# A change to a kernel

A Trainium2 kernel in raw Bass. Each change is traced through the code before it is run; then its result is given, and at the end why.

## The inputs

From the reference program:

~~~python
kernel_name = 'mk_gnn_preln_d4_gnn_r32_772ee2'
~~~

The reference program's inputs, by name, type and shape:

~~~text
x: float32 [3125, 96]
src: int32 [53125]
dst: int32 [53125]
edge_attr_4: float32 [53125, 4]
L0_gnn_W_in: float32 [96, 96]
L0_gnn_b_in: float32 [96]
L0_gnn_gcn_W: float32 [3, 96, 96]
L0_gnn_gcn_b: float32 [3, 96]
L0_gnn_W_out: float32 [96, 96]
L0_gnn_b_out: float32 [96]
L1_gnn_W_node: float32 [96, 96]
L1_gnn_b_node: float32 [96]
L1_gnn_g_node: float32 [96]
L1_gnn_beta_node: float32 [96]
L1_gnn_W_edge: float32 [4, 96]
L1_gnn_b_edge: float32 [96]
L1_gnn_g_edge: float32 [96]
L1_gnn_beta_edge: float32 [96]
L1_gnn_W_msg: float32 [288, 96]
L1_gnn_b_msg: float32 [96]
L1_gnn_g_msg: float32 [96]
L1_gnn_beta_msg: float32 [96]
L2_gnn_W: float32 [96, 96]
L2_gnn_att_src: float32 [96]
L2_gnn_att_dst: float32 [96]
L2_gnn_bias: float32 [96]
L3_gnn_Wl: float32 [96, 96]
L3_gnn_bl: float32 [96]
L3_gnn_Wr: float32 [96, 96]
L3_gnn_gamma: float32 [96]
L3_gnn_beta: float32 [96]
~~~

## The kernel

This version passes the check below. Parts that the changes do not touch are left out, as marked.

~~~python
import concourse.bass as bass
import numpy as np
from concourse import mybir
from contextlib import ExitStack
DT = mybir.dt
ALU = mybir.AluOpType
ACT = mybir.ActivationFunctionType
AX = mybir.AxisListType
N, E, D, DE = 3125, 53125, 96, 4
# ... lines 10 to 27 stand in the diff
LN_EPS = 1e-5
BN_EPS = 1e-5
LOGIT_BOUND = 40.0
# ... lines 31 to 33 left out
def build_program(nc, x, dst_tiles, src_tiles, dst_lanes, dst_runs, src_runs, edge_attr_T, weights_T,
                  weights_msg_edge, edge_W, edge_cols, bias_rows, out):
    fp32, fp16, bf16, i32, i16, u32 = DT.float32, DT.float16, DT.bfloat16, DT.int32, DT.int16, DT.uint32
    ctx = ExitStack()
    with ctx:
        def sb(name, shape, dt):
            return ctx.enter_context(nc.sbuf_tensor(name, shape, dt))
        def sem(name):
            return ctx.enter_context(nc.semaphore(name))
        def carver(region):
            at = [0]
            def take(lanes, words):
                piece = region[0:lanes, at[0]:at[0] + words]
                at[0] += words
                assert at[0] <= region.shape[1], at[0]
                return piece
            return take
        P_dram = nc.dram_tensor("src_part", [N, D], fp32).ap()
        Q_dram = nc.dram_tensor("dst_part", [N, D], fp32).ap()
        F_dram = nc.dram_tensor("dst_part_at_first_edge", [E, D], fp32).ap()
        S_dram = nc.dram_tensor("running_sums", [E, D], fp32).ap()
        F_runs = F_dram.rearrange("(p j) c -> p j c", p=P)
        S_runs = S_dram.rearrange("(p j) c -> p j c", p=P)
        CT = sb("counts_T", [P, B, NPAD], fp16)
        CT_words = CT[:, :, :].rearrange("p b n -> p (b n)").bitcast(fp32)
        NWORDS = B * NPAD // 2
# ... lines 60 to 72 stand in the diff
        upto_pos = sb("edges_upto", [P, 2, B], fp32)
        dinv = sb("dinv", [P, B], fp32)
        lnm = sb("lnm", [P, B], fp32)
        lnv = sb("lnv", [P, B], fp32)
        row_of = sb("row_of", [P, 2, B], i32)
        bn_rows = sb("bn_rows", [P, 2, D], fp32)
# ... lines 79 to 85 stand in the diff
        cols = take(RR, 3 * RC).rearrange("p (r c) -> p r c", r=3)
        e_dst = take(RR, RC * P).bitcast(i32)
        e_src = take(RR, RC * P).bitcast(i32)
        f_q, f_r = take(RR, RC * P), take(RR, RC * P)
        sel = take(RR, RC * S // 2).bitcast(fp16).rearrange("p (c s) -> p c s", c=RC)
        sel_a = take(RR, S // 2).bitcast(fp16)
        tq = take(RR, 4 * RC * P // 2 ).bitcast(fp16).rearrange("p (q c i) -> p q c i", q=4, c=RC)
# ... lines 93 to 104 stand in the diff
        run_ring = take(P, 2 * T).bitcast(i32).rearrange("p (r t) -> p r t", r=2)
# ... lines 106 to 117 stand in the diff
        RE = take(D, 2 * G * P).rearrange("p (s w) -> p s w", s=2)
        squares = take(P, G * P)
        SO, Dr = (take(P, 2 * G * D).rearrange("p (s k c) -> p s k c", s=2, k=G) for _ in range(2))
        same = take(P, T)
# ... lines 122 to 135 left out
        take = carver(AR)
        HS = take(P, B * (D + 1)).rearrange("p (b c) -> p b c", b=B)
# ... lines 138 to 150 left out
        H = AR[0:P, 0:2400].rearrange("p (b c) -> p b c", c=D)
        SPL = AR[0:P, 2400:4800].bitcast(fp16).rearrange("p (s b c) -> p s b c", s=2, c=D)
        take = carver(AR[:, 4800:6000])
        top_spread = take(P, P)
# ... lines 155 to 160 stand in the diff
        PS = ctx.enter_context(nc.psum_tensor("PS", [128, 4096], fp32))
        PT = [PS[:, 1024 * k:1024 * k + 640].rearrange("p (k c) -> p k c", c=128) for k in range(2)]
        PO = [PS[:, 2048 + 1024 * k:2048 + 1024 * k + 640].rearrange("p (k c) -> p k c", c=128) for k in range(2)]
# ... lines 164 to 170 stand in the diff
        att_w = sem("att_w")
        ends_ready, ends_psum = sem("ends_ready"), sem("ends_psum")
        att_added, att_bounded = sem("att_added"), sem("att_bounded")
        max_step, acc_T, diag_ready, row_psum = (
            sem("max_step"), sem("acc_T"), sem("diag_ready"), sem("row_psum"))
        att_cols, bend_done, exp_done, w_done, att_psum = (
            sem("att_cols"), sem("bend_done"), sem("exp_done"), sem("w_done"), sem("att_psum"))
# ... lines 178 to 185 stand in the diff
        ld_d = [sem(f"ld_d{k}") for k in range(2)]
        st_s = [sem(f"st_s{k}") for k in range(2)]
        rows_here = [sem(f"rows_here{k}") for k in range(4)]
        pq_ready, p_stored, q_stored, q_first, d_scattered = (
            sem("pq_ready"), sem("p_stored"), sem("q_stored"), sem("q_first"), sem("d_scattered"))
        pre_psum, pre_relu, src_in, z_ready, q_step, s_step, y_done, sq_done, sq_summed, rpart_psum = (
            sem("pre_psum"), sem("pre_relu"), sem("src_in"), sem("z_ready"), sem("q_step"), sem("s_step"), sem("y_done"),
# ... lines 193 to 195 left out
        def reach(eng, s, v):
            if not isinstance(v, int) or v > 0:
                eng.wait_ge(s, v)
# ... lines 199 to 208 left out
        def before(it, c, end=NCH):
            return not isinstance(it, int) or 4 * it + c < end
        def src_blocks(eng, body, last=True):
            for i in range(5):
                body(i, i)
            with eng.Fori(0, (B - 5) // 10 - (not last)) as it:
                for j in range(5, 15):
                    body(it * 10 + j, j % 10)
            if not last:
# ... lines 218 to 232 stand in the diff
        split_ready, agg_psum, agg_sbuf = sem("split_ready"), sem("agg_psum"), sem("agg_sbuf")
        var_ready, std_ready = sem("var_ready"), sem("std_ready")
        y_ready, bn_sum = sem("y_ready"), sem("bn_sum")
        tb_ones = sem("tb_ones")
        out_ready, stored = sem("out_ready"), sem("stored")
        block = ctx.enter_context(nc.Block())
        @block.sync
        def _(sp):
# ... lines 241 to 246 left out
            for k in range(8):
                sp.dma_start(WT[0:D, k, :], weights_T[k]).then_inc(ld_w, 16)
            sp.dma_start(WT[D:D + 1, :, :], bias_rows[0:8].rearrange("(o k) c -> o k c", o=1)).then_inc(ld_w, 16)
            sp.wait_ge(runs_below, 1)
            sp.dma_start(X[:, :, :], x.rearrange("(b p) c -> p b c", p=P)).then_inc(ld_x, 16)
            for k, row in enumerate((11, 12, 13, 4)):
# ... lines 253 to 267 stand in the diff
            sp.dma_start(WT[D:D + 1, 0:3, :], bias_rows[8:11].rearrange("(o k) c -> o k c", o=1)).then_inc(ld_w, 16)
            for k in range(4):
                sp.dma_start(ROWS[:, k, :], bias_rows[14 + k:15 + k, :].to_broadcast([P, D])).then_inc(ld_p, 16)
# ... lines 271 to 275 left out
            def load_idx(it, c):
                slot, used = ring(it, c, 4)
# ... lines 278 to 286 left out
            def load_attr_and_dst(it, c):
                slot, i = c % 2, it * 4 + c
# ... lines 289 to 315 left out
            for k in range(2):
                sp.dma_start(ROWS[:, k, :], bias_rows[21 + k:22 + k, :].to_broadcast([P, D])).then_inc(ld_p, 16)
            for g in range(NG):
                sp.wait_ge(out_ready, g + 1)
                sp.dma_start(out.rearrange("(b p) c -> p b c", p=P)[:, G * g:G * g + G, :], X[:, G * g:G * g + G, :]
                             ).then_inc(stored, 16)
# ... lines 322 to 328 stand in the diff
                      allow_small_or_imprecise_dtypes=True).then_inc(pool_consts, 1)
# ... lines 330 to 344 stand in the diff
                    if n >= 2:
                        pool.wait_ge(runs_counted, n - 1)
                    pool.indirect_dma_start(out=run_ring[:, n % 2, :], out_offset=None, in_=dst_runs,
                                            in_offset=bass.IndirectOffsetOnAxis(ap=row_of[:, q, b:b + 1].bitcast(u32), axis=0)
                                            ).then_inc(run_rows_here[n % 2], 16)
            pool.wait_ge(pq_ready, 1)
            pool.wait_ge(d_zero, 16 * NCH)
            for b in range(B):
                pool.indirect_dma_start(out=F_dram, out_offset=bass.IndirectOffsetOnAxis(ap=row_of[:, 0, b:b + 1].bitcast(u32), axis=0),
                                        in_=H[:, b, :], in_offset=None, bounds_check=E - 1, oob_is_err=False
                                        ).then_inc(d_scattered, 16)
            pool.wait_ge(q_stored, 16)
            pool.wait_ge(q_step, 1)
            pool.indirect_dma_start(out=QB[:, 0, 0, :], out_offset=None, in_=Q_dram,
                                    in_offset=bass.IndirectOffsetOnAxis(ap=dst_first[:, :].bitcast(u32), axis=0)).then_inc(q_first, 16)
# ... lines 360 to 389 left out
        def _(dve):
            chain = [0]
            def link(ins):
                chain[0] += 1
                ins.then_inc(dve_chain, 1)
                dve.wait_ge(dve_chain, chain[0])
            def floor_div(out, in_, d):
                link(dve.tensor_scalar(out, in_, 1.0 / d, 0.5 / d - 0.5, ALU.mult, ALU.add))
                link(dve.tensor_scalar(out, out, ROUND, ROUND, ALU.add, ALU.subtract))
            r_w0, r_w1, r_d, r_z, r_cum, r_o, r_next, r_v = (rows[:, k, :] for k in range(8))
            dve.wait_ge(ld_rows, 32)
            floor_div(r_w0, rows_i[:, 0, :], W)
            floor_div(r_w1, rows_i[:, 1, :], W)
# ... lines 403 to 409 stand in the diff
            link(dve.tensor_copy(r_next[:, 0:T - 1], r_o[:, 1:T]))
            dve.tensor_tensor(r_v, r_w0, r_o, ALU.subtract).then_inc(step_rows, 1)
# ... lines 412 to 434 left out
            HALF = S // 2
            dve.wait_ge(step_tables, 1)
            for h in range(2):
                s = slice(h * HALF, (h + 1) * HALF)
                ps = [PS[0:P, (4 * h + q) * 512:(4 * h + q) * 512 + HALF] for q in range(4)]
                link(dve.tensor_copy(keyL[:, s], ps[0]))
# ... lines 441 to 487 stand in the diff
            def over_blocks(v, nb=B):
                return v.unsqueeze(2).to_broadcast([P, nb, D])
            def over_nodes(v, nb=B):
                return v.to_broadcast([P, nb, D])
            def rsqrt(v):
                n_chain[0] += 1
                dve.wait_ge(std_ready, n_chain[0])
                link(dve.reciprocal(v, v))
# ... lines 496 to 539 left out
            def split(scale, scaled_first):
                reach(dve, agg_psum, len(PB) * n_split[0])
                n_split[0] += 1
                for k in range(len(PB)):
# ... lines 544 to 546 left out
                    dve.scalar_tensor_tensor(SPL[:, 1, bl, :], v, scale, SPL[:, 0, bl, :], ALU.mult, ALU.subtract
                                             ).then_inc(split_ready, 1)
            def summed_products(use):
                for k in range(len(PB)):
                    bl, nb = blocks_of(k)
                    dve.wait_ge(prod_psum, n_prod[0] + 1)
# ... lines 553 to 576 stand in the diff
            layer_norm()
            def to_h(bl, ps, g):
# ... lines 579 to 583 left out
            for l in range(3):
# ... lines 585 to 588 left out
                def conv(k, bl, nb, ps):
# ... lines 590 to 595 left out
                    else:
                        link(ins)
# ... lines 598 to 609 stand in the diff
            n_bn = [0]
            def sum_nodes(v, row):
                dve.tensor_reduce(row, v.rearrange("p b c -> p c b"), AX.X, ALU.add).then_inc(y_ready, 1)
                n_bn[0] += 1
                dve.wait_ge(bn_sum, n_bn[0])
            def batch_norm(v, square, gamma, beta, use, then=None):
                mean, scale = bn_rows[:, 0:1, :], bn_rows[:, 1:2, :]
# ... lines 617 to 861 left out
            batch_norm(H, Y, ROWS[:, 0:1, :], ROWS[:, 1:2, :],
                       use=lambda bl: dve.scalar_tensor_tensor(X[:, bl, :], H[:, bl, :], 0.0, X[:, bl, :], ALU.max, ALU.add
                                                               ).then_inc(out_ready, 1))
# ... lines 865 to 871 stand in the diff
                                     start=True, stop=True)
            last.then_inc(step_cols, 1)
            pe.wait_ge(tile_tables, 1)
            HALF = S // 2
            for h in range(2):
                for q in range(4):
                    for c in range(RC):
                        last = pe.matmul(PS[0:P, (4 * h + q) * 512:(4 * h + q) * 512 + HALF], tq[:, q, c, :],
                                         sel[:, c, h * HALF:(h + 1) * HALF], start=(c == 0), stop=(c == RC - 1))
            last.then_inc(step_tables, 1)
            pe.wait_ge(runs_below, 1)
            pe.wait_ge(step_tables_used, 1)
            for q in range(2):
                for b in range(B):
# ... lines 886 to 913 stand in the diff
                pe.wait_ge(prod_used, n_prod[0]) if n_prod[0] else None
                for g in range(NG):
# ... lines 916 to 920 left out
                    for k in range(G):
                        last = pe.transpose(PT[n_t[0] % 2][0:D, k, 0:P], H[:, g * G + k, :], ident[:, :])
# ... lines 923 to 925 left out
            def products(w, rows_in, more=None):
                for g in range(NG):
                    if n_prod[0] >= 2:
                        pe.wait_ge(prod_used, n_prod[0] - 1)
                    for k in range(G):
                        n0 = (g * G + k) * P
                        last = pe.matmul(PO[n_prod[0] % 2][0:P, k, 0:D], TB[0:rows_in, n0:n0 + P], WT[0:rows_in, w, :],
                                         start=True, stop=True)
                        if more is not None:
# ... lines 935 to 941 stand in the diff
                    n0, nn = PB[k]
                    for s in range(2):
                        last = pe.matmul(PS[0:D, 512 * (k % 4):512 * (k % 4) + nn],
                                         SPL[:, s, b, :] if isinstance(b, int) else SPL[:, s, bass.ds(b, 1), :].rearrange("p o c -> p (o c)"),
                                         CT[:, b, n0:n0 + nn] if isinstance(b, int) else CT[:, bass.ds(b, 1), n0:n0 + nn].rearrange("p o n -> p (o n)"),
                                         start=first and s == 0, stop=final and s == 1)
                    return last
                def product(k):
                    n0, nn = PB[k]
                    pe.wait_ge(agg_sbuf, done + k + 1)
                    reach(pe, prod_used, n_prod[0] - 1)
                    for c in range(nn // P):
                        last = pe.matmul(PO[n_prod[0] % 2][0:P, c, 0:D], TB[0:D, n0 + c * P:n0 + (c + 1) * P], WT[0:D, w, :],
                                         start=True, stop=True)
                    last.then_inc(prod_psum, 1)
# ... lines 957 to 981 stand in the diff
            for l in range(3):
                pe.wait_ge(top_ready, l + 1)
# ... lines 984 to 992 stand in the diff
            products(6, D)
            products(5, D + 1)
# ... lines 995 to 1002 left out
            def pre(it, c):
# ... lines 1004 to 1006 left out
                for k in range(G):
                    last = pe.matmul(psE[:, k, :], eW[:, :], ea[:, slot, k * P:(k + 1) * P], start=True, stop=True)
                last.then_inc(pre_psum, 1)
            def edge_step(it, c):
# ... lines 1011 to 1013 left out
                for k in range(G):
                    last = pe.matmul(psR[c % 2][:, k, :], RE[:, c % 2, k * P:(k + 1) * P], W3[:, :], start=True, stop=True)
# ... lines 1016 to 1054 left out
            for k, (n0, nn) in enumerate(DST):
                nc_ = nn // P
                reach(pe, ox_ready, k - 1)
                def weighted(i, slot):
# ... lines 1059 to 1064 left out
                    for c in range(nc_):
                        last = pe.matmul(PSO[k % 2][:, c, 0:D + 1], att[:, slot % 5, c * P:(c + 1) * P],
# ... lines 1067 to 1071 left out
                for c in range(nc_):
                    last = pe.matmul(PSO[k % 2][:, c, 0:D + 1], att[:, (B - 1) % 5, c * P:(c + 1) * P], HS[:, B - 1, :],
# ... lines 1074 to 1080 left out
        def _(act):
            n_t, n_prod, n_agg, n_var = [0], [0], [0], [0]
            def root(v):
                n_var[0] += 1
                act.wait_ge(var_ready, n_var[0])
                act.activation(v, v, ACT.Sqrt).then_inc(std_ready, 1)
            def transposes():
                if n_prod[0]:
                    act.wait_ge(prod_psum, n_prod[0])
                for g in range(NG):
                    act.wait_ge(hT_psum, n_t[0] + 1)
                    act.activation(TB[0:D, g * G * P:(g + 1) * G * P].rearrange("p (k n) -> p k n", k=G),
                                   PT[n_t[0] % 2][0:D, :, 0:P], ACT.Copy).then_inc(hT_sbuf, 1)
# ... lines 1094 to 1155 stand in the diff
            ones_row()
# ... lines 1157 to 1164 stand in the diff
            root(lnv[:, :])
            transposes()
# ... lines 1167 to 1230 left out
    zeros = np.zeros(D, np.float32)
# ... lines 1232 to 1234 left out
    rows = [i["L0_gnn_b_in"], zeros, zeros, zeros, i["L0_gnn_b_out"], i["L1_gnn_b_node"], zeros, i["L1_gnn_b_msg"],
            zeros, i["L3_gnn_bl"], zeros, *i[gcn + "b"],
            *(i["L1_gnn_" + k] for k in ("g_node", "beta_node", "g_msg", "beta_msg")),
            *(i["L2_gnn_" + k] for k in ("att_src", "att_dst", "bias")), i["L3_gnn_gamma"], i["L3_gnn_beta"]]
# ... lines 1239 to 1255 left out
~~~

## The check

Each version is built for the chip and then run in the instruction-level simulator with its race detector on. The run must end, and the outputs must be finite and agree with the reference within bounds. A version can fail by a data race, a semaphore race, a deadlock, NaN or inf, wrong values, a read of memory that it has not written, or a refusal by the build. The simulator fills memory that was never written with NaN and refuses most reads of bytes that still belong to an earlier tile.

## Change 1, to the kernel above

~~~diff
--- before.py
+++ after.py
@@ -10,18 +10,22 @@
 P = 125
 B = N // P
 T = E // P
-W = 10
+W = 20
 NWIN = -(-N // W)
-NPAD = NWIN * W
+NPAD = N + 1
 U = 8
 S = -(-(T + NWIN - 1) // U) * U
-RING = 4
-AHEAD = 3
-SPAD = S + AHEAD
+SLOTS = 6
+HOTS = 6
+PER_WAIT = 4
 RC, RR = 5, T // 5
 ROUND = 12582912.0
 G = 5
 NG = B // G
+ST = 500
+NST = -(-E // ST)
+UNITS = 3 * 7 * B
+STAT_AT = {i * UNITS // NST: i for i in range(NST)}
 PB = [(b * 500, min(500, N - b * 500)) for b in range(7)]
 DST = PB[-1:] + PB[:-1]
 NCH = T // G
@@ -60,13 +64,11 @@
         CT_own = [CT[:, :, :].rearrange("p b n -> p (b n)")[:, 0:(B - 1) * (NPAD + P)].rearrange("p (b w) -> p b w", b=B - 1)[:, :, 0:P],
                   CT[:, B - 1:B, (B - 1) * P:B * P]]
         SETUP = 12600
-        POOL_ZEROS, DVE_ZEROS = 5600, 4400
         X = sb("X", [P, B, D], fp32)
         AR = sb("arena", [128, 9125], fp32)
         ident = sb("ident", [P, P], fp32)
         identb = sb("identb", [P, P], bf16)
         ones = sb("ones", [P, P], fp32)
-        iota_w = sb("iota_w", [P, B * W], i16)
         WT = sb("weights", [D + 1, 8, D], fp32)
         ROWS = sb("node_row_params", [P, 4, D], fp32)
         node_id = sb("node_id", [P, B], fp32)
@@ -79,7 +81,7 @@
         W3 = sb("W3", [D, D], fp32)
         eW = sb("eW", [DE + 1, D], fp32)
         ecols = sb("ecols", [D, 6], fp32)
-        tcol = iota_w[0:D, :].bitcast(fp32)[:, 0:D + 1]
+        esum = sb("esum", [D, 2, NST], fp32)
         take = carver(CT_words[:, NWORDS - SETUP:NWORDS])
         rows = take(1, 8 * T).rearrange("p (r t) -> p r t", r=8)
         rows_i = take(1, 2 * T).bitcast(i32).rearrange("p (r t) -> p r t", r=2)
@@ -93,12 +95,13 @@
         wrow = take(P, S)
         trow = take(P, S)
         take = carver(AR)
-        keyL = take(P, SPAD)
-        keyR = take(P, SPAD)
+        keyL = take(P, S)
+        keyR = take(P, S)
         onehotL = take(P, U * 64).bitcast(bf16).rearrange("p (r k) -> p r k", r=U)[:, :, 0:P]
-        dist = take(P, U * 64).bitcast(bf16).rearrange("p (r k) -> p r k", r=U)[:, :, 0:P]
-        onehotR = take(P, 4 * B * W // 2).bitcast(fp16).rearrange("p (r k) -> p r k", r=4)
-        win_addr = take(1, S).bitcast(i32)
+        onehotR = take(P, U * B * W // 2).bitcast(fp16).rearrange("p (r k) -> p r k", r=U)
+        slot_at = take(1, S).bitcast(i32)
+        slot_wait = take(1, S // PER_WAIT).bitcast(i32)
+        steps_upto = take(1, 2 * P).bitcast(i32)
         iota_s = take(P, S // 2).bitcast(i16)
         below_words = take(P, 3126)
         below = below_words.bitcast(bf16).rearrange("p (q n) -> p q n", q=2)
@@ -106,12 +109,11 @@
         node_edge, counted = take(P, 2 * B), take(P, 2 * B)
         run_last = take(P, 1).bitcast(i32)
         ones_b = take(P, 1).bitcast(bf16)[:, 0:1]
-        zeros = take(P, G * D)
-        esum = take(D, 2 * NCH).rearrange("p (q i) -> p q i", q=2)
-        take = carver(below_words)
-        attr = take(DE + 1, G * P)
-        feat = take(D, G * P)
-        feat_sq = take(D, G * P)
+        zeros = below_words[:, 0:G * D]
+        wlast, wdiv = below_words[0:1, 0:S], below_words[0:1, S:2 * S]
+        wsign = [below_words[0:P, 2 * S:3 * S], below_words[0:P, 4 * S:5 * S]]
+        iota_w = below_words[:, 3 * S:3 * S + B * W // 2].bitcast(i16)
+        upto_col = counted[:, 2 * B - 2:2 * B]
         iota_n = X[:, :, :].rearrange("p b c -> p (b c)").bitcast(i16)[:, 0:3126]
         take = carver(AR)
         ea = take(DE + 1, 2 * G * P).rearrange("p (s w) -> p s w", s=2)
@@ -155,6 +157,9 @@
         maxima = take(P, len(PB))
         top, half_scale, unscale = take(P, 1), take(P, 1), take(P, 1)
         dinv_unscaled = take(P, B)
+        spare = take(P, 2 * ST)
+        attr = spare[0:DE + 1, :].rearrange("p (s w) -> p s w", s=2)
+        tcol = spare[0:D, 0:D + 1]
         Y = AR[0:P, 2400:4800].rearrange("p (b c) -> p b c", c=D)
         TB = AR[0:D + 1, 6000:9125]
         TMP = [AR[0:P, 6000 + n0:6000 + n0 + nn // P * D].rearrange("p (b c) -> p b c", c=D) for n0, nn in PB]
@@ -164,7 +169,8 @@
         psR = [PS[0:P, 1024 * k:1024 * k + 640].rearrange("p (k c) -> p k c", c=128)[:, :, 0:D] for k in (1, 2)]
         psE = PT[0][0:D, :, 0:P]
         msg_sq = PS[0:P, 3072:3072 + G * D]
-        psF = PS[0:D, 2048:2688].rearrange("p (k c) -> p k c", c=128)[:, :, 0:P]
+        psF = [PS[0:D, 512 * k:512 * k + ST] for k in (5, 7)]
+        slots = [PS[0:P, 512 * k:512 * k + B * W] for k in range(SLOTS)]
         PSA = PS[0:P, 1024:1536].rearrange("p (c n) -> p c n", c=4)
         att_rows = [[PS[0:P, 512 * (3 + 2 * k + r):512 * (3 + 2 * k + r) + 512] for r in range(2)] for k in range(2)]
         PSO = [PS[0:P, 512 * k:512 * k + 512].rearrange("p (c n) -> p c n", c=4) for k in range(2)]
@@ -178,8 +184,9 @@
         turns = sem("turns")
         ox_ready, tanh_done = sem("ox_ready"), sem("tanh_done")
         d_zero, zeros_set = sem("d_zero"), sem("zeros_set")
-        attr_ones, ld_attr, sq_read, sq_total = sem("attr_ones"), sem("ld_attr"), sem("sq_read"), sem("sq_total")
-        ea_ones, stat_pre, feat_free, stat_sums = sem("ea_ones"), sem("stat_pre"), sem("feat_free"), sem("stat_sums")
+        attr_ones, sq_read, sq_total = sem("attr_ones"), sem("sq_read"), sem("sq_total")
+        ld_attr = [sem(f"ld_attr{k}") for k in range(2)]
+        ea_ones, stat_pre, feat_here, stat_sums = sem("ea_ones"), sem("stat_pre"), sem("feat_here"), sem("stat_sums")
         edge_shift, edge_const, edge_const_psum, ld_e = sem("edge_shift"), sem("edge_const"), sem("edge_const_psum"), sem("ld_e")
         ld_ea = [sem(f"ld_ea{k}") for k in range(2)]
         ld_idx = [sem(f"ld_idx{k}") for k in range(4)]
@@ -218,15 +225,15 @@
                 for i in range(B - 10, B - 1):
                     body(i, i % 10)
         ld_edges, ld_rows, ld_w, ld_x, ld_p = sem("ld_edges"), sem("ld_rows"), sem("ld_w"), sem("ld_x"), sem("ld_p")
-        pool_consts, counts_zero = sem("pool_consts"), sem("counts_zero")
+        pool_consts = sem("pool_consts")
         dve_chain = sem("dve_chain")
         step_rows, step_cols, tile_tables, step_tables, step_tables_used = (
             sem("step_rows"), sem("step_cols"), sem("tile_tables"), sem("step_tables"), sem("step_tables_used"))
         runs_below, runs_below_sum, run_rows_known, runs_counted = (
             sem("runs_below"), sem("runs_below_sum"), sem("run_rows_known"), sem("runs_counted"))
         run_rows_here = [sem(f"run_rows_here{k}") for k in range(2)]
-        left_dist, left_hot = sem("left_dist"), sem("left_hot")
-        onehots, step_counts, counts_added = sem("onehots"), sem("step_counts"), sem("counts_added")
+        upto_cols, win_tables, win_iota, hots_zero = sem("upto_cols"), sem("win_tables"), sem("win_iota"), sem("hots_zero")
+        onehots, step_counts, window_out, slot_free = sem("onehots"), sem("step_counts"), sem("window_out"), sem("slot_free")
         h_ready, hT_psum, hT_sbuf = sem("h_ready"), sem("hT_psum"), sem("hT_sbuf")
         prod_psum, prod_used = sem("prod_psum"), sem("prod_used")
         top_ready = sem("top_ready")
@@ -253,15 +260,15 @@
                 sp.dma_start(ROWS[:, k, :], bias_rows[row:row + 1, :].to_broadcast([P, D])).then_inc(ld_p, 16)
             for dram, tile in ((edge_W, eW[:, :]), (edge_cols, ecols[:, 0:2]), (weights_msg_edge, W3[:, :])):
                 sp.dma_start(tile, dram).then_inc(ld_e, 16)
+            sp.wait_ge(zeros_set, 1)
+            for i in range(NCH):
+                reach(sp, d_zero, 16 * (i - 7))
+                sp.dma_start(F_runs[:, i * G:i * G + G, :], zeros.rearrange("p (k c) -> p k c", k=G)).then_inc(d_zero, 16)
             sp.wait_ge(attr_ones, 1)
-            sp.wait_ge(zeros_set, 1)
-            def load_attr(i):
-                sp.dma_start(attr[0:DE, :], edge_attr_T[:, bass.ds(i * (G * P), G * P)]).then_inc(ld_attr, 16)
-                sp.dma_start(F_runs[:, bass.ds(i * G, G), :], zeros.rearrange("p (k c) -> p k c", k=G)).then_inc(d_zero, 16)
-            load_attr(0)
-            with sp.Fori(1, NCH) as i:
-                sp.wait_ge(stat_pre, i)
-                load_attr(i)
+            for i in range(NST):
+                n = min(ST, E - i * ST)
+                reach(sp, stat_pre, i - 1)
+                sp.dma_start(attr[0:DE, i % 2, 0:n], edge_attr_T[:, i * ST:i * ST + n]).then_inc(ld_attr[i % 2], 16)
             sp.wait_ge(layer_done, 1)
             for k in range(3):
                 sp.dma_start(WT[0:D, k, :], weights_T[8 + k]).then_inc(ld_w, 16)
@@ -322,7 +329,6 @@
             sp.wait_ge(stored, 16 * NG)
         @block.gpsimd
         def _(pool):
-            pool.iota(iota_w[:, :], pattern=[[1, B * W]], base=0, channel_multiplier=0).then_inc(pool_consts, 1)
             pool.iota(iota_s, pattern=[[1, S]], base=0, channel_multiplier=0).then_inc(pool_consts, 1)
             pool.iota(iota_n, pattern=[[1, 3126]], base=0, channel_multiplier=0).then_inc(pool_consts, 1)
             pool.iota(node_id[:, :], pattern=[[P, B]], base=0, channel_multiplier=1,
@@ -330,15 +336,18 @@
             pool.memset(ident[:, :], 0.0).then_inc(pool_consts, 1)
             pool.memset(ones[:, :], 1.0).then_inc(pool_consts, 1)
             pool.memset(ones_b, 1.0).then_inc(pool_consts, 1)
-            pool.wait_ge(pool_consts, 7)
+            pool.wait_ge(pool_consts, 6)
             pool.affine_select(out=ident[:, :], in_=ident[:, :], compare_op=ALU.not_equal, fill=1.0,
                                base=0, pattern=[[-1, P]], channel_multiplier=1).then_inc(pool_consts, 1)
-            pool.wait_ge(pool_consts, 8)
+            pool.wait_ge(pool_consts, 7)
             pool.tensor_copy(identb[:, :], ident[:, :]).then_inc(pool_consts, 1)
-            pool.memset(CT_words[:, 0:NWORDS - SETUP], 0.0).then_inc(counts_zero, 1)
+            pool.memset(onehotL[:, 0, :], 0.0).then_inc(hots_zero, 1)
+            pool.memset(onehotR[:, 0, :], 0.0).then_inc(hots_zero, 1)
+            pool.wait_ge(runs_below_sum, 1)
+            pool.iota(iota_w, pattern=[[1, B * W]], base=0, channel_multiplier=0).then_inc(win_iota, 1)
+            pool.wait_ge(run_rows_known, 1)
+            pool.wait_ge(win_tables, 2)
             pool.memset(zeros, 0.0).then_inc(zeros_set, 1)
-            pool.wait_ge(run_rows_known, 1)
-            pool.memset(CT_words[:, NWORDS - SETUP:NWORDS - SETUP + POOL_ZEROS], 0.0).then_inc(counts_zero, 1)
             for q in range(2):
                 for b in range(B):
                     n = q * B + b
@@ -403,7 +412,7 @@
             link(dve.tensor_tensor(r_d, r_w1, r_w0, ALU.subtract))
             link(dve.memset(r_z, 0.0))
             link(dve.tensor_tensor_scan(r_cum, r_d, r_z, 0.0, ALU.add, ALU.add))
-            dve.wait_ge(pool_consts, 9)
+            dve.wait_ge(pool_consts, 8)
             link(dve.tensor_tensor(r_o, r_cum, r_d, ALU.subtract))
             link(dve.tensor_tensor(r_o, r_o, iota_s[0:1, 0:T], ALU.add))
             link(dve.memset(r_next, 30000.0))
@@ -441,47 +450,36 @@
                 link(dve.tensor_tensor(wrow[:, s], ps[3], iota_s[:, s], ALU.add))
                 link(dve.tensor_tensor(trow[:, s], ps[1], wrow[:, s], ALU.subtract))
                 link(dve.scalar_tensor_tensor(keyR[:, s], trow[:, s], float(B * W), ps[2], ALU.mult, ALU.add))
-            link(dve.memset(keyL[:, S:SPAD], -1.0))
-            link(dve.memset(keyR[:, S:SPAD], -1.0))
-            dve.tensor_scalar(win_addr, wrow[0:1, :], float(NWIN - 1), None, ALU.min).then_inc(step_tables_used, 1)
-            dve.wait_ge(step_tables_used, 1)
+            dve.engine_nop().then_inc(step_tables_used, 1)
             dve.wait_ge(runs_below_sum, 1)
             link(dve.tensor_scalar(upto_pos[:, :, :], PS[0:P, 0:2 * B].rearrange("p (q b) -> p q b", q=2), float(P - 1), None, ALU.min))
             link(dve.tensor_scalar(node_edge[:, 0:B], node_id[:, :], 0.5, None, ALU.add))
             link(dve.tensor_scalar(node_edge[:, B:2 * B], node_id[:, :], 0.5, None, ALU.subtract))
             dve.tensor_copy(row_of[:, :, :], upto_pos[:, :, :]).then_inc(run_rows_known, 1)
-            dve.memset(CT_words[:, NWORDS - DVE_ZEROS:NWORDS], 0.0).then_inc(counts_zero, 1)
-            dve.memset(attr, 1.0).then_inc(attr_ones, 1)
-            dve.engine_nop().then_inc(feat_free, 1)
-            dve.wait_ge(counts_zero, 4)
-            def onehot(slot, n):
-                dve.tensor_scalar(onehotR[:, slot, :], iota_w[:, :], keyR[:, bass.ds(n, 1)], None, ALU.is_equal).then_inc(onehots, 1)
-            for n in range(AHEAD):
-                onehot(n, n)
-            dve.engine_nop().then_inc(counts_added, RING)
-            def count_adds(first, steps):
-                _, win = nc.values_load_multi_w_load_instructions(
-                    win_addr[0:1, bass.ds(first, steps)], engines=[mybir.EngineType.DVE], min_val=0, max_val=NWIN - 1,
-                    skip_runtime_bounds_check_because="a sorted list's windows, clamped to the last")
-                for j in range(steps):
-                    if (j + AHEAD) % U == U - 1:
-                        dve.tensor_scalar(onehotL[:, U - 1, :], iota_w[:, 0:P], keyL[:, bass.ds(first + (j + AHEAD), 1)], None, ALU.is_equal)
-                    onehot((j + AHEAD) % 4, first + (j + AHEAD))
-                    dve.wait_ge(step_counts, first + (j + 1))
-                    dve.wait_ge(counts_added, first + (j + RING))
-                    window = CT[:, :, bass.ds(win[j] * W, W)]
-                    dve.tensor_tensor(window, window, PS[0:P, 512 * (j % RING):512 * (j % RING) + B * W].rearrange("p (b w) -> p b w", b=B),
-                                      ALU.add).then_inc(counts_added, 1)
-            with dve.Fori(0, S // (2 * U)) as it:
-                count_adds(it * (2 * U), 2 * U)
-            if S % (2 * U):
-                count_adds(S - U, U)
+            dve.wait_ge(run_rows_known, 1)
+            link(dve.tensor_scalar(wlast, wrow[0:1, :], float(NWIN - 1), None, ALU.min))
+            floor_div(wdiv, wlast, SLOTS)
+            link(dve.scalar_tensor_tensor(wdiv, wdiv, -float(SLOTS), wlast, ALU.mult, ALU.add))
+            link(dve.tensor_scalar(slot_at, wdiv, 512.0, None, ALU.mult))
+            link(dve.tensor_scalar(slot_wait, wlast.rearrange("p (g j) -> p g j", j=PER_WAIT)[:, :, PER_WAIT - 1], 1.0, None, ALU.add))
+            dve.engine_nop().then_inc(win_tables, 1)
+            dve.wait_ge(step_counts, 1 + U)
+            dve.tensor_scalar(steps_upto, PS[0:1, 7 * 512:7 * 512 + 2 * P], 0.5, 0.5 * S + (1.0 + U), ALU.mult, ALU.add).then_inc(win_tables, 1)
+            dve.wait_ge(win_iota, 1)
+            dve.wait_ge(slot_free, SLOTS)
+            with dve.Fori(0, S // U) as it:
+                for j in range(U):
+                    s = it * U + j
+                    dve.wait_ge(step_counts, it * U + (j + 2))
+                    dve.tensor_scalar(onehotL[:, j, :], iota_w[:, 0:P], keyL[:, bass.ds(s, 1)], None, ALU.is_equal)
+                    dve.tensor_scalar(onehotR[:, j, :], iota_w[:, :], keyR[:, bass.ds(s, 1)], None, ALU.is_equal).then_inc(onehots, 1)
             dve.wait_ge(runs_counted, 2 * B)
             link(dve.tensor_scalar(counted, counted, 0.5, 0.5 * T, ALU.mult, ALU.add))
             link(dve.scalar_tensor_tensor(upto_pos[:, :, :], upto_pos[:, :, :], float(T),
                                           counted.rearrange("p (q b) -> p q b", q=2), ALU.mult, ALU.add))
             link(dve.tensor_tensor(deg[:, :], upto_pos[:, 0, :], upto_pos[:, 1, :], ALU.subtract))
-            dve.wait_ge(counts_added, S + RING)
+            dve.wait_ge(window_out, NWIN)
+            dve.memset(attr, 1.0).then_inc(attr_ones, 1)
             for own in CT_own:
                 link(dve.tensor_tensor(own, own, identb[:, :].unsqueeze(1).to_broadcast([P, own.shape[1], P]), ALU.add))
             n_prod, n_chain = [0], [0]
@@ -553,24 +551,6 @@
                     use(k, bl, nb, PO[n_prod[0] % 2][0:P, 0:nb, 0:D])
                     n_prod[0] += 1
                 dve.wait_ge(prod_used, n_prod[0])
-            s_ = lambda k: ecols[:, k:k + 1]
-            dve.wait_ge(stat_sums, NCH)
-            dve.wait_ge(ld_e, 48)
-            link(dve.tensor_reduce(ecols[:, 3:5], esum, AX.X, ALU.add))
-            link(dve.tensor_scalar(ecols[:, 3:5], ecols[:, 3:5], 1.0 / E, None, ALU.mult))
-            link(dve.tensor_tensor(s_(5), s_(3), s_(2), ALU.add))
-            link(dve.tensor_tensor(s_(5), s_(5), s_(5), ALU.mult))
-            link(dve.tensor_tensor(s_(4), s_(4), s_(5), ALU.subtract))
-            dve.tensor_scalar(s_(4), s_(4), 0.0, BN_EPS, ALU.max, ALU.add).then_inc(var_ready, 1)
-            rsqrt(s_(4))
-            link(dve.tensor_tensor(s_(4), s_(4), s_(0), ALU.mult))
-            link(dve.tensor_tensor(s_(5), s_(3), s_(4), ALU.mult))
-            link(dve.memset(tcol, 0.0))
-            dve.tensor_tensor(tcol[:, D:D + 1], s_(1), s_(5), ALU.subtract).then_inc(edge_const, 1)
-            dve.wait_ge(edge_const_psum, 1)
-            dve.wait_ge(ld_w, 144)
-            link(dve.tensor_scalar(W3[:, :], W3[:, :], s_(4), None, ALU.mult))
-            link(dve.tensor_tensor(WT[D:D + 1, 7, :], WT[D:D + 1, 7, :], PS[D:D + 1, 0:D], ALU.add))
             dve.tensor_scalar(dinv[:, :], deg[:, :], 1.0, None, ALU.add).then_inc(var_ready, 1)
             rsqrt(dinv[:, :])
             dve.wait_ge(ld_x, 16)
@@ -598,12 +578,30 @@
                     if l < 2:
                         scaled(k)
                 summed_products(conv)
+            s_ = lambda k: ecols[:, k:k + 1]
+            dve.wait_ge(stat_sums, NST)
+            dve.wait_ge(ld_e, 48)
+            link(dve.tensor_reduce(ecols[:, 3:5], esum[:, :, :], AX.X, ALU.add))
+            link(dve.tensor_scalar(ecols[:, 3:5], ecols[:, 3:5], 1.0 / E, None, ALU.mult))
+            link(dve.tensor_tensor(s_(5), s_(3), s_(2), ALU.add))
+            link(dve.tensor_tensor(s_(5), s_(5), s_(5), ALU.mult))
+            link(dve.tensor_tensor(s_(4), s_(4), s_(5), ALU.subtract))
+            dve.tensor_scalar(s_(4), s_(4), 0.0, BN_EPS, ALU.max, ALU.add).then_inc(var_ready, 1)
+            rsqrt(s_(4))
+            link(dve.tensor_tensor(s_(4), s_(4), s_(0), ALU.mult))
+            link(dve.tensor_tensor(s_(5), s_(3), s_(4), ALU.mult))
+            link(dve.memset(tcol, 0.0))
+            dve.tensor_tensor(tcol[:, D:D + 1], s_(1), s_(5), ALU.subtract).then_inc(edge_const, 1)
             def to_x(bl, ps, g):
                 dve.tensor_tensor(X[:, bl, :], ps, X[:, bl, :], ALU.add).then_inc(prod_used, 1)
                 dve.wait_ge(prod_used, n_prod[0] + 1)
                 deviations(bl, G)
             products(to_x)
             dve.engine_nop().then_inc(layer_done, 1)
+            dve.wait_ge(edge_const_psum, 1)
+            dve.wait_ge(ld_w, 144)
+            link(dve.tensor_scalar(W3[:, :], W3[:, :], s_(4), None, ALU.mult))
+            link(dve.tensor_tensor(WT[D:D + 1, 7, :], WT[D:D + 1, 7, :], PS[D:D + 1, 0:D], ALU.add))
             layer_norm(known=True)
             def relu_to_y(bl, ps, g):
                 dve.tensor_scalar(Y[:, bl, :], ps, 0.0, None, ALU.max).then_inc(prod_used, 1)
@@ -865,7 +863,7 @@
         @block.tensor
         def _(pe):
             pe.wait_ge(step_rows, 1)
-            pe.wait_ge(pool_consts, 9)
+            pe.wait_ge(pool_consts, 8)
             for k, r in enumerate((5, 6, 7)):
                 for c in range(RC):
                     last = pe.matmul(PS[0:RR, k * RC + c:k * RC + c + 1], rows[:, r, c * RR:(c + 1) * RR], ones[0:1, 0:1],
@@ -886,28 +884,30 @@
                     last = pe.matmul(PS[0:P, q * B + b:q * B + b + 1], below[:, q, b * P:(b + 1) * P], ones_b, start=True, stop=True)
             last.then_inc(runs_below_sum, 1)
             pe.wait_ge(run_rows_known, 1)
-            def count_step(it, j):
-                pe.wait_ge(onehots, it * U + (j + 1))
-                if j % 4 == 0:
-                    pe.wait_ge(left_hot, it * 2 + (j // 4 + 1))
-                pe.wait_ge(counts_added, it * U + (j + 1))
-                pe.matmul(PS[0:P, 512 * (j % RING):512 * (j % RING) + B * W], onehotL[:, j, :], onehotR[:, j % 4, :],
-                          start=True, stop=True).then_inc(step_counts, 1)
-            stats = NCH
-            pe.wait_ge(ld_e, 48)
-            with pe.Fori(0, stats) as it:
+            pe.wait_ge(upto_cols, 2)
+            for q in range(2):
+                last = pe.matmul(PS[0:1, 7 * 512 + q * P:7 * 512 + (q + 1) * P], upto_col[:, q:q + 1], ident[:, :], start=True, stop=True)
+            last.then_inc(step_counts, 1 + U)
+            pe.wait_ge(hots_zero, 2)
+            for k in range(SLOTS):
+                last = pe.matmul(slots[k], onehotL[:, 0, :], onehotR[:, 0, :], start=True, stop=True)
+            last.then_inc(slot_free, SLOTS)
+            pe.wait_ge(win_tables, 2)
+            freed = pe.alloc_register("windows_freed")
+            with pe.Fori(0, S // U) as it:
+                _, at = nc.values_load_multi_w_load_instructions(
+                    slot_at[0:1, bass.ds(it * U, U)], engines=[mybir.EngineType.PE], min_val=0, max_val=512 * (SLOTS - 1),
+                    skip_runtime_bounds_check_because="a remainder by the number of slots, times a bank")
+                _, free = nc.values_load_multi_w_load_instructions(
+                    slot_wait[0:1, bass.ds(it * (U // PER_WAIT), U // PER_WAIT)], engines=[mybir.EngineType.PE], min_val=1, max_val=NWIN,
+                    skip_runtime_bounds_check_because="a window that is clamped to the last, plus one")
                 for j in range(U):
-                    count_step(it, j)
-                    if j == 0:
-                        pe.wait_ge(ld_attr, it * 16 + 16)
-                        pe.wait_ge(feat_free, it + 1)
-                    if j < G:
-                        last = pe.matmul(psF[:, j, :], eW[:, :], attr[:, j * P:(j + 1) * P], start=True, stop=True)
-                    if j == G - 1:
-                        last.then_inc(stat_pre, 1)
-            with pe.Fori(stats, S // U) as it:
-                for j in range(U):
-                    count_step(it, j)
+                    if j % PER_WAIT == 0:
+                        pe.reg_alu(freed, free[j // PER_WAIT], 1, ALU.max)
+                        pe.wait_ge(slot_free, freed)
+                    pe.wait_ge(onehots, it * U + (j + 1))
+                    pe.matmul(PS[0:P, bass.ds(at[j], B * W)], onehotL[:, j, :], onehotR[:, j, :], start=False, stop=True,
+                              skip_group_check=True).then_inc(step_counts, 1)
             n_t, n_prod, n_agg = [0], [0], [0]
             n_h = [0]
             def transposes(grouped=False):
@@ -935,7 +935,12 @@
                             last = pe.matmul(PO[n_prod[0] % 2][0:P, k, D:D + 2], TB[0:D, n0:n0 + P], more, start=True, stop=True)
                     last.then_inc(prod_psum, 1)
                     n_prod[0] += 1
-            def edge_sums(w):
+            def feature_matmul(i):
+                n = min(ST, E - i * ST)
+                pe.wait_ge(ld_attr[i % 2], (i // 2 + 1) * 16)
+                reach(pe, stat_sums, i - 1)
+                pe.matmul(psF[i % 2][:, 0:n], eW[:, :], attr[:, i % 2, 0:n], start=True, stop=True).then_inc(stat_pre, 1)
+            def edge_sums(w, layer=None):
                 done = len(PB) * n_agg[0]
                 n_agg[0] += 1
                 def src_block(k, b, first=False, final=False):
@@ -957,25 +962,20 @@
                     n_prod[0] += 1
                 for k in range(len(PB)):
                     reach(pe, agg_sbuf, done + k - 3)
-                    if k == 0:
-                        for b in range(B - 1):
-                            if b % 4 == 0:
-                                pe.wait_ge(split_ready, done + b // 4 + 1)
-                            src_block(k, b, first=b == 0)
-                        pe.wait_ge(split_ready, done + len(PB))
-                    else:
-                        for b in range(4):
-                            src_block(k, b, first=b == 0)
-                        product(k - 1)
-                        with pe.Fori(0, 4) as it:
-                            for j in range(5):
-                                src_block(k, it * 5 + (j + 4))
-                    src_block(k, B - 1, final=True).then_inc(agg_psum, 1)
+                    for b in range(B):
+                        if k == 0 and b % 4 == 0:
+                            pe.wait_ge(split_ready, done + b // 4 + 1)
+                        last = src_block(k, b, first=b == 0, final=b == B - 1)
+                        if b == B - 1:
+                            last.then_inc(agg_psum, 1)
+                        if k and b == 3:
+                            product(k - 1)
+                        if layer is not None and (layer * len(PB) + k) * B + b in STAT_AT:
+                            feature_matmul(STAT_AT[(layer * len(PB) + k) * B + b])
                 product(len(PB) - 1)
             pe.wait_ge(ld_w, 144)
-            pe.wait_ge(counts_added, RING + S)
-            pe.wait_ge(edge_const, 1)
-            pe.matmul(PS[0:D + 1, 0:D], tcol, W3[:, :], start=True, stop=True).then_inc(edge_const_psum, 1)
+            pe.wait_ge(window_out, NWIN)
+            pe.wait_ge(ld_e, 48)
             pe.wait_ge(tb_ones, 1)
             transposes(grouped=True)
             products(0, D + 1)
@@ -984,9 +984,12 @@
                 reach(pe, prod_used, n_prod[0] - 1)
                 pe.matmul(PO[n_prod[0] % 2][0:P, 0, 0:P], top_spread, ident[:, :], start=True, stop=True).then_inc(prod_psum, 1)
                 n_prod[0] += 1
-                edge_sums(1 + l)
+                edge_sums(1 + l, l)
             transposes()
+            pe.wait_ge(stat_sums, NST)
             products(4, D)
+            pe.wait_ge(edge_const, 1)
+            pe.matmul(PS[0:D + 1, 0:D], tcol, W3[:, :], start=True, stop=True).then_inc(edge_const_psum, 1)
             transposes(grouped=True)
             pe.wait_ge(tb_ones, 2)
             products(7, D + 1)
@@ -1094,62 +1097,54 @@
                     n_t[0] += 1
             def ones_row():
                 act.activation(TB[D:D + 1, :], ones[D:D + 1, 0:1].to_broadcast([1, N]), ACT.Copy).then_inc(tb_ones, 1)
-            def agg_out():
+            def feature_sums(i):
+                n = min(ST, E - i * ST)
+                v = psF[i % 2][:, 0:n]
+                act.wait_ge(stat_pre, i + 1)
+                act.activation(v, v, ACT.Relu, accum_out=esum[:, 0, i:i + 1]).then_inc(feat_here, 1)
+                act.wait_ge(feat_here, i + 1)
+                if i == 0:
+                    act.activation(ecols[:, 2:3], esum[:, 0, 0:1], ACT.Copy, scale=-1.0 / ST).then_inc(edge_shift, 1)
+                    act.wait_ge(edge_shift, 1)
+                act.activation(v, v, ACT.Square, bias=ecols[:, 2:3], accum_out=esum[:, 1, i:i + 1]).then_inc(stat_sums, 1)
+            def agg_out(layer=None):
                 for k, (n0, nn) in enumerate(PB):
+                    if layer is not None:
+                        first = (layer * len(PB) + k) * B
+                        for u in range(first, first + B):
+                            if u in STAT_AT:
+                                feature_sums(STAT_AT[u])
                     act.wait_ge(agg_psum, n_agg[0] + 1)
                     act.activation(TB[0:D, n0:n0 + nn], PS[0:D, 512 * (k % 4):512 * (k % 4) + nn], ACT.Copy).then_inc(agg_sbuf, 1)
                     n_agg[0] += 1
-            def left_onehots(it, h):
-                reach(act, left_hot, it * 2 + (h - 1))
-                js = range(4 * h, 4 * h + 4 - h)
-                for j in js:
-                    act.activation(dist[:, j, :], iota_w[:, 0:P], ACT.Abs, bias=keyL[:, bass.ds(it * U + j, 1)],
-                                   scale=-1.0).then_inc(left_dist, 1)
-                act.wait_ge(left_dist, it * (U - 1) + js[-1] + 1)
-                reach(act, step_counts, it * U + 4 * (h - 1))
-                act.activation(onehotL[:, js[0]:js[-1] + 1, :], dist[:, js[0]:js[-1] + 1, :], ACT.Relu,
-                               bias=ones[:, 0:1], scale=-1.0).then_inc(left_hot, 1)
-            def count_row(it, r):
-                act.wait_ge(run_rows_here[r], it * 16 + 16)
-                act.activation(run_ring[:, r, :], run_ring[:, r, :], ACT.Sign, bias=node_edge[:, bass.ds(it * 2 + r, 1)],
-                               scale=-1.0, accum_out=counted[:, bass.ds(it * 2 + r, 1)]).then_inc(runs_counted, 1)
+            def count_row(n):
+                act.wait_ge(run_rows_here[n % 2], n // 2 * 16 + 16)
+                act.activation(run_ring[:, n % 2, :], run_ring[:, n % 2, :], ACT.Sign, bias=node_edge[:, n:n + 1],
+                               scale=-1.0, accum_out=counted[:, n:n + 1]).then_inc(runs_counted, 1)
+            def clear(k):
+                act.activation(slots[k], ones[0:P, 0:1].to_broadcast([P, B * W]), ACT.Copy, scale=0.0).then_inc(slot_free, 1)
             act.wait_ge(run_rows_known, 1)
-            act.activation(CT_words[:, NWORDS - SETUP + POOL_ZEROS:NWORDS - DVE_ZEROS],
-                           ones[0:P, 0:1].to_broadcast([P, SETUP - POOL_ZEROS - DVE_ZEROS]), ACT.Copy, scale=0.0).then_inc(counts_zero, 1)
-            act.wait_ge(runs_below_sum, 1)
-            def feature_sum(i):
-                act.wait_ge(stat_pre, i + 1)
-                reach(act, stat_sums, i)
-                act.activation(feat.rearrange("p (k n) -> p k n", k=G), psF, ACT.Relu,
-                               accum_out=esum[:, 0, bass.ds(i, 1)]).then_inc(feat_free, 1)
-            def feature_squares(i):
-                act.wait_ge(feat_free, i + 2)
-                if isinstance(i, int):
-                    act.activation(ecols[:, 2:3], esum[:, 0, 0:1], ACT.Copy, scale=-1.0 / (G * P)).then_inc(edge_shift, 1)
-                    act.wait_ge(edge_shift, 1)
-                act.activation(feat_sq, feat, ACT.Square, bias=ecols[:, 2:3],
-                               accum_out=esum[:, 1, bass.ds(i, 1)]).then_inc(stat_sums, 1)
-            def round_of(it, rows, stats=True):
-                left_onehots(it + 1, 0)
-                if rows:
-                    count_row(it, 0)
-                if stats:
-                    feature_sum(it)
-                left_onehots(it + 1, 1)
-                if rows:
-                    count_row(it, 1)
-                if stats:
-                    feature_squares(it)
-            left_onehots(0, 0)
-            left_onehots(0, 1)
-            round_of(0, True)
-            with act.Fori(1, B) as it:
-                round_of(it, True)
-            with act.Fori(B, NCH) as it:
-                round_of(it, False)
-            with act.Fori(NCH, S // U - 1) as it:
-                round_of(it, False, False)
-            root(ecols[:, 4:5])
+            for q in range(2):
+                act.activation(wsign[q], wrow, ACT.Sign, bias=node_edge[:, q:q + 1], scale=-1.0, accum_out=upto_col[:, q:q + 1]
+                               ).then_inc(upto_cols, 1)
+            act.wait_ge(win_tables, 2)
+            steps = act.alloc_register("steps_upto")
+            for w in range(NWIN):
+                if w % U == 0:
+                    n = min(U, NWIN - w)
+                    _, upto = nc.values_load_multi_w_load_instructions(
+                        steps_upto[0:1, w:w + n], engines=[mybir.EngineType.Activation], min_val=1 + U, max_val=S + 1 + U,
+                        skip_runtime_bounds_check_because="a count of steps, plus what the count starts from")
+                n = min(W, N - w * W)
+                act.reg_alu(steps, upto[w % U], 1, ALU.max)
+                act.wait_ge(step_counts, steps)
+                act.activation(CT[:, :, w * W:w * W + n], slots[w % SLOTS].rearrange("p (b w) -> p b w", b=B)[:, :, 0:n], ACT.Copy
+                               ).then_inc(window_out, 1)
+                if w:
+                    act.wait_ge(window_out, w)
+                    clear((w - 1) % SLOTS)
+                if w % 3 == 2 and w // 3 < 2 * B:
+                    count_row(w // 3)
             act.wait_ge(d_zero, 16 * NCH)
             root(dinv[:, :])
             root(lnv[:, :])
@@ -1157,8 +1152,9 @@
             transposes()
             n_prod[0] += NG
             for l in range(3):
-                agg_out()
+                agg_out(l)
                 n_prod[0] += len(PB) + 1
+            root(ecols[:, 4:5])
             transposes()
             ones_row()
             n_prod[0] += NG
~~~

### Trace

1. Hunks in order:
- Constants: `W=20`, `NPAD=N+1`, `SLOTS=6`, `PER_WAIT=4`, `ST=500`, `STAT_AT`.
- Buffers: `iota_w`, `zeros` and `wsign` become views of `below_words`; `attr` and `tcol` become views of a new `spare`; `esum` becomes its own tensor.
- PSUM: six `slots` in banks 0 to 5, step totals in bank 7, later `psF` in banks 5 and 7.
- Semaphores: `slot_free`, `window_out`, `win_tables`, `upto_cols`, `win_iota`, `hots_zero`, `feat_here`, `ld_attr[2]`.
- SP: all `d_zero` DMAs first, then the attribute loads.
- Pool: new memsets and a late `iota_w`.
- DVE: window tables, both one-hots, late `attr` memset, edge statistics moved later.
- PE: register-addressed accumulation, unrolled edge sums with feature matmuls.
- ACT: window evacuation, slot clearing, feature sums.

2. Sizes. `NWIN = ceil(3125/20) = 157`. `T = 425`, so `S` is 581 rounded up to 584, with `S//U = 73` and `S//PER_WAIT = 146`. One window is 25*20 = 500 fp32, inside a 512-word bank.

3. Is a one-hot overwritten early? Step s rewrites slot s%8 after `step_counts >= s+2`. The count starts at 1+U = 9, and matmul s-8 brings it to 9+(s-7) = s+2. Step 0 waits 2, step 8 waits 10, step 583 waits 585. Each wait is exact.

4. Is a PSUM slot reused early? Window w needs w-6 cleared, which is w-5 clears, so `slot_free >= 6+w-5 = w+1`. `slot_wait` holds `wlast+1` of the last step in four: window 6 waits 7 and window 156 waits 157. ACT clears w-1 only after `window_out >= w`. For ordinary adjacent windows a group of four spans few windows, so the clear it needs does not depend on its own matmuls. No cycle appears.

5. Does `start=False` accumulate properly? The initial `start=True` zero matmuls set the bits of columns 0 to 499. The Trainium skill's PSUM page says ScalarE writes leave `has_written` alone, so matmuls after a clear add onto zero. The values are sound.

6. Does ACT evacuate a window after every write to its bank? `wsign` sums sign(w+0.5-`wrow`), giving 2c-S, and `steps_upto` becomes 9+c, with c the steps whose `wrow <= w`. This uses raw `wrow`, while the slot uses `wlast = min(wrow, 156)`. `r_next` ends in 30000 and `wrow = ps[3] + s`, so padding steps continue the last tile with rising `wrow`. Real steps number at most 425+156 = 581, leaving at least three of 584 as padding.

7. Follow the padding with the final edge in window 156. Padding has `wrow` 157, 158, 159, not counted in c. Its slot is 156%6 = 0, bank 0, and its PE matmuls still run with `start=False`. ACT's read of `slots[0]` for w=156 waits only for 9+c. The padding matmuls wait for `onehots` and for `slot_free >= 157`, which is met by the clear of window 150. DVE's one-hots wait only on `step_counts`. Nothing orders ACT's bank 0 read with those PE writes. The PSUM page says that TensorE writing and ScalarE reading one bank and quadrant together is a collision.

8. Arena overlap. Setup offsets: `keyL` 584, `keyR` 1168, `onehotL` 1680, `onehotR` 3680, `slot_at` 4264, `slot_wait` 4410, `steps_upto` 4660, `iota_s` 4952. `below_words` is therefore 4952 to 8078, and `zeros` is 4952 to 5432. The remaining takes end by about 9030, within 9125. Inside `below_words`, `wsign[0]` (1168-1752), `iota_w` (1752-2002) and `wsign[1]` (2336-2920) are disjoint; `zeros` overlays `wlast` but waits `win_tables >= 2`.

9. `spare` starts at 4800+125+7+3+25 = 4960 and ends at 5960. `attr` is its partitions 0 to 4, so it overlaps `zeros` at words 4960 to 5431. DVE runs `dve.memset(attr, 1.0)` after `window_out >= 157` and `runs_counted >= 50`. SP's 85 DMAs read `zeros` and increment `d_zero`. Does DVE observe `d_zero` first? ACT waits `16 * NCH` only after its window loop and its last `window_out`. Pool's run gathers do not wait for it, and SP's throttle (`16*(i-7)`) signals nobody. The DMA reads and this memset are unordered. Timing may let the DMAs finish early, but no wait says so; a late one would scatter ones into `F_dram`.

10. Feature matmuls. `psF` is banks 5 and 7. Inside `edge_sums`, products use four columns of 128, banks 4 and 6, and aggregates use banks 0 to 3. Before `products(4)`, PE waits `stat_sums >= NST` (107). `feature_matmul(i)` waits `stat_sums >= i-1`, protecting the parity bank. SP reloads `attr` after `stat_pre >= i-1`, and each parity has its own load semaphore. These close.

11. Moved constant matmul: `edge_const` follows `memset(tcol)` and its write, and DVE consumes bank 0 before the next layer norm. `layer_done` releases weight loads into `WT` entries 0 to 2 only, separate from entry 7. No fault there.

12. Forecast: table arithmetic and wait counts hold, so deadlock or wrong sums are unlikely. Two accesses lack ordering: ACT's last window read against padding matmuls in bank 0, and the `attr` memset against DMA reads of `zeros`. Both exist for any ordinary input, and a race detector should report one of them first.

Verdict before the run: it fails with a data race (chance of passing: 7 in 100).

### Result

The version failed with a semaphore race.

~~~text
SemaphoreRace: SP (I-85) waits for semaphore $117 d_zero >= 16, which can be met by SP (I-76) (incremented it to 16) and also by SP (I-83) (incremented it to 128): on hardware the wait may pass after either.
~~~

## Trying a fix

The message gives SP's wait `d_zero >= 16`, met by I-76 bringing 16 or by I-83 bringing 128. In the new zeroing loop that is the throttle `reach(sp, d_zero, 16 * (i - 7))` at i = 8: DMAs 0 to 7 are all out, their 8 * 16 increments make 128, and nothing orders the seven uncounted ones. Later passes repeat it. A repair must count every DMA issued so far; doing so every eighth DMA keeps the pacing and one semaphore. Two more orderings are missing, per steps 7 and 9: padding matmuls against the evacuation of window 156, and the `attr` memset against DMA reads of `zeros`. The last window must wait for all S steps, 9 + 584 = 593, and DVE for `16 * NCH`.

~~~diff
--- before.py
+++ after.py
@@ -263,5 +263,6 @@
             sp.wait_ge(zeros_set, 1)
             for i in range(NCH):
-                reach(sp, d_zero, 16 * (i - 7))
+                if i % 8 == 0:
+                    reach(sp, d_zero, 16 * i)
                 sp.dma_start(F_runs[:, i * G:i * G + G, :], zeros.rearrange("p (k c) -> p k c", k=G)).then_inc(d_zero, 16)
             sp.wait_ge(attr_ones, 1)
@@ -480,4 +481,5 @@
             link(dve.tensor_tensor(deg[:, :], upto_pos[:, 0, :], upto_pos[:, 1, :], ALU.subtract))
             dve.wait_ge(window_out, NWIN)
+            dve.wait_ge(d_zero, 16 * NCH)
             dve.memset(attr, 1.0).then_inc(attr_ones, 1)
             for own in CT_own:
@@ -1138,5 +1140,5 @@
                 n = min(W, N - w * W)
                 act.reg_alu(steps, upto[w % U], 1, ALU.max)
-                act.wait_ge(step_counts, steps)
+                act.wait_ge(step_counts, steps if w < NWIN - 1 else S + 1 + U)
                 act.activation(CT[:, :, w * W:w * W + n], slots[w % SLOTS].rearrange("p (b w) -> p b w", b=B)[:, :, 0:n], ACT.Copy
                                ).then_inc(window_out, 1)
~~~

Each throttle wait now counts all increments issued, and later ones follow it. `window_out` at 157 now also implies that the padding matmuls are over. No cycle should arise: those matmuls need `slot_free >= 157`, reached by the clear of window 150, and the zeroing DMAs precede SP's wait on `attr_ones`. DVE's new wait also protects `dinv_unscaled`, which shares eight words with `zeros`. The remaining risk is a further fault hidden in left-out lines or in the register-addressed accumulation. Chance of passing: 71 in 100.

The patched version passed the check.

The pass confirms that waiting for all `16 * i` removes the ambiguity and that the three hunks together build and run; the patched version was not run on a chip. The two ordering hunks were not tested alone. "must count every DMA" is too strong: separate semaphores also serve. The patch gives up overlap between batches of eight. An empty first window still lets ACT read slot 0 unordered with its zero matmul.

## Why change 1 failed

The deciding rule is that, on a semaphore raised only by DMAs, an increment a wait did not count is safe only when ordered after the wait or after the increments it counted. DMAs in flight together have neither order: the Trainium skill's DMA page says completion is not FIFO per issuing engine.

The loop wait was only a throttle. The DMAs write disjoint `F_runs` rows, and Pool and ACT wait for the full total, so by the code this ambiguity corrupts nothing on a chip. Before the change, `d_zero` had only those total waits among the printed lines.

The trace in hindsight. Step 9 stopped short. It quoted the throttle `16*(i-7)` and used it only to say that SP signals nobody. It never asked which DMA can meet that wait. Steps 3, 4 and 10 recounted other semaphores, and step 12 then called the wait counts sound, which is false for `d_zero`. Step 12 and the verdict also expected one of the two data races to be reported first; the detector reported this semaphore race instead.

The data race that step 9 does name is well argued: `attr` overlaps `zeros`, and DVE did not wait for the DMAs. The patched version adds that wait before the memset. Step 7's padding race is also plausible; there the last window now waits for `S + 1 + U`. No message confirms either.

One place went unvisited. `win_tables` needs only count 9, which PE signals before the initial zero matmuls, so an empty first window could be read early. The patched version leaves that open; an ACT wait for `slot_free >= SLOTS` before the window loop would close it.

To carry over. When a change adds a wait on a semaphore shared by several in-flight DMAs, count how many are outstanding at the first real wait. A count short of the total issued so far can be met by a DMA that it does not count, unless that DMA is ordered after the ones that it does count.
